# A change to a kernel

A Trainium2 kernel in raw Bass. Each change is traced through the code before it is run; then its result is given, and at the end why.

## The inputs

The reference program's inputs, by name, type and shape:

~~~text
L0_attn_hidden_states: float32 [4, 256, 512]
L0_attn_Wq: float32 [512, 512]
L0_attn_Wk: float32 [128, 512]
L0_attn_Wv: float32 [128, 512]
L0_attn_Wo: float32 [512, 512]
L0_ffn_w_gate: float32 [8, 170, 64]
L0_ffn_w_up: float32 [8, 170, 64]
L0_ffn_w_down: float32 [8, 64, 170]
L1_attn_Wq: float32 [512, 512]
L1_attn_Wk: float32 [512, 512]
L1_attn_Wv: float32 [512, 512]
L1_attn_Wo: float32 [512, 512]
L1_ffn_qweight: int32 [64, 512]
L1_ffn_qzeros: int32 [4, 64]
L1_ffn_scales: float16 [4, 512]
L1_ffn_g_idx: int32 [512]
L1_ffn_bias: float16 [512]
L2_attn_Wq: float32 [512, 512]
L2_attn_Wk: float32 [512, 128]
L2_attn_Wv: float32 [512, 128]
L2_attn_Wo: float32 [512, 512]
L2_ffn_w1: float32 [1792, 512]
L2_ffn_w1_scale: float32 [14, 4]
L2_ffn_w3: float32 [1792, 512]
L2_ffn_w3_scale: float32 [14, 4]
L2_ffn_w2: float32 [512, 1792]
L2_ffn_w2_scale: float32 [4, 14]
L3_attn_Wq: float32 [512, 512]
L3_attn_Wk: float32 [512, 128]
L3_attn_Wv: float32 [512, 128]
L3_attn_Wo: float32 [512, 512]
L3_ffn_U1: float32 [512, 128]
L3_ffn_V1: float32 [128, 2752]
L3_ffn_U2: float32 [1376, 128]
L3_ffn_V2: float32 [128, 512]
L3_ffn_b1: float32 [2752]
L3_ffn_b2: float32 [512]
~~~

## The kernel

This version passes the check below. Parts that the changes do not touch are left out, as marked.

~~~python
from contextlib import ExitStack
import concourse.bass as bass
import numpy as np
from concourse import mybir
F32 = mybir.dt.float32
F32R = mybir.dt.float32r
BF16 = mybir.dt.bfloat16
F16 = mybir.dt.float16
I32 = mybir.dt.int32
ALU = mybir.AluOpType
ACT = mybir.ActivationFunctionType
AX = mybir.AxisListType
P = 128
D = 512
KC = D // P
SEQS, SEQ = 4, 256
TILES = SEQS * SEQ // P
HEADS, HD = 32, 16
UNITS = 2 * SEQS
RUN = 2 * UNITS
UH = 16
GROUPS = UH // 4
# ... lines 23 to 37 left out
HC3 = 11
INTER3 = 1376
OCT = 8
HBUFS = {0: 4, 2: 4, 3: 5}
W2BUFS = 4
HIDDEN_CHUNKS = {0: HC0, 2: HC2, 3: HC3}
# ... lines 44 to 58 left out
def ternary_pieces():
    pieces, gate_up, down, steps = [], [], [], []
# ... lines 61 to 70 left out
    return pieces, gate_up, down, steps
# ... lines 72 to 79 left out
GROUP_SLOTS = {(8, 0): 0, (8, 1): 1, (9, 1): 2, (9, 3): 3}
TILE1_SLOTS = {(10, 3): 0, (11, 0): 1, (11, 1): 2, (11, 3): 3, (12, 0): 4, (12, 1): 5, (12, 3): 6, (13, 0): 7}
# ... lines 82 to 88 stand in the diff
CHUNK3_SLOTS = {(14, 1): 0, (14, 2): 1, (14, 3): 2, (15, 0): 3, (15, 1): 4, (15, 2): 5, (15, 3): 6}
CHUNKS3_EARLY = 7
# ... lines 91 to 97 left out
def context_bank(r, U):
    return 6 if U < RUN - 1 else (5, 4)[r]
# ... lines 100 to 121 left out
        self.sem = ctx.enter_context(nc.semaphore(name))
        self.per_layer = per_layer
    def at(self, layer, n):
        return self.sem, sum(self.per_layer[:layer]) + n
class Banks:
    def __init__(self, nc, ctx):
        self.ps = ctx.enter_context(nc.psum_tensor("bank", [P, 8, 512], F32))
# ... lines 129 to 133 left out
    def claim(self, key, bank, n=1):
        earlier = [self.emptied(k) for k in dict.fromkeys(self.holder[bank:bank + n]) if k is not None]
        self.where[key] = (bank, self.uses[bank], n)
        self.uses[bank] += 1
        self.holder[bank:bank + n] = [key] * n
        return self.tensor(key), earlier
    def tensor(self, key):
        bank, _, n = self.where[key]
        return self.ps[:, bank, :] if n == 1 else self.ps[:, bank:bank + n, :]
    def filled(self, key):
        bank, use, _ = self.where[key]
        return self.full[bank], use + 1
    def emptied(self, key):
        bank, use, _ = self.where[key]
        return self.free[bank], use + 1
    def fills(self, key):
        return self.full[self.where[key][0]]
    def empties(self, key):
        return self.free[self.where[key][0]]
def program(nc, a, out):
    ctx = ExitStack()
    with ctx:
# ... lines 156 to 160 left out
        def place(name, shape, dt, at=None):
            size = 2 if dt in (BF16, F16) else 4
            n = size
            for s in shape[1:]:
                n *= s
            n = (n + 31) // 32 * 32
            off = top[0] if at is None else at[0]
            t = nc.alloc_sbuf_tensor_at(name, shape, dt, offset=off)
            if at is None:
                top[0] += n
            else:
                at[0] += n
            names[name] = (off, n)
            return t
        def place_both(name, shape, at=None):
# ... lines 176 to 178 left out
        gate = place("gate", [P, TILES, D], F32)
        xn = [nc.alloc_sbuf_tensor_at(f"xn{i}", [P, D], F32, offset=names["gate"][0] + i * D * 4) for i in range(TILES)]
# ... lines 181 to 194 left out
        from_xT_hi, from_xT_lo = names["xT_hi"][0], names["xT_lo"][0]
# ... lines 196 to 198 left out
        WP = top[0]
        top[0] += 2 * KC * D * 4
        R = top[0]
# ... lines 202 to 220 left out
        at = [WA]
# ... lines 222 to 263 left out
        first = {"qstack": WP - R, "kstack": WP - R + 8192, "rope_cos": WP - R + 10240, "rope_sin": WP - R + 12800,
# ... lines 265 to 271 left out
        A = [attention_set(0, first, 0), attention_set(1, first, 0), attention_set(2, second, P), attention_set(3, second, P)]
# ... lines 273 to 282 left out
        silu, h_hi, h_whole, h_lo = {}, {}, {}, {}
# ... lines 284 to 289 left out
        at = [R]
# ... lines 291 to 297 left out
        at = [WP]
# ... lines 299 to 305 left out
        at = [from_xT_lo]
# ... lines 307 to 312 left out
        at = [from_xT_lo + 8192]
# ... lines 314 to 320 left out
        assert at[0] <= from_xT_lo + 16384
# ... lines 322 to 324 left out
        at = [from_zq]
        W1h = [place(f"W1h{i}", [P, D], F16, at) for i in range(2)]
        assert at[0] == from_xT_lo + 16384
        at = [R + after_first]
# ... lines 329 to 334 stand in the diff
        W2_hi, W2_whole, W2_lo = [], [], []
        for i, start in enumerate((WA + 12288, WP, R, R + 12288)):
# ... lines 337 to 342 left out
        shapes3 = {"U1": [P, KC, P], "U2": [P, HC3, P], "V2": [P, D], "V1": [P, 2, HC3, P]}
        W3_hi, W3_whole, W3_lo = {}, {}, {}
        at = [WB]
        for n in shapes3:
# ... lines 347 to 352 stand in the diff
            W3_hi[n] = place(f"{n}_hi", shapes3[n], F32R, at)
        PT_hi.append(place("PT_hi1", [P, 512], F32R, at))
        assert at[0] == WA + QKV_BYTES
        at = [R + 10240]
        PT_lo.append(place("PT_lo1", [P, 512], F32R, at))
        at = [R]
# ... lines 359 to 361 left out
        assert at[0] <= R + 8192
        at = [from_xT_hi]
# ... lines 364 to 369 stand in the diff
            name, chunks = splits3[i]
            return W[name][:, :, chunks, :] if name == "V1" else W[name][:]
        B = Banks(nc, ctx)
        x_in = [sem(f"x_loaded{i}") for i in range(SEQS)]
# ... lines 374 to 383 left out
        w2_in = [sem(f"ffn2_chunk_loaded{i}") for i in range(W2BUFS)]
        m_rows = [sem(f"max_rows_placed{i}") for i in range(2)]
        out_done = sem("output_stored")
        def mark(name, per_layer):
            return Mark(nc, ctx, name, per_layer)
# ... lines 389 to 406 left out
        w_high = mark("weights_high", [0, 0, 2 * HC2, len(splits3)])
        w_low = mark("weights_low", [0, 0, 2 * HC2, len(splits3)])
        h_high = mark("hidden_high", [2 * HC0, 0, 2 * HC2, 2 * HC3])
        h_low = mark("hidden_low", [2 * HC0, 0, 2 * HC2, 2 * HC3])
        h_used = mark("hidden_used", [2 * (HC0 - 1), 0, 2 * (HC2 - 1), 2 * (HC3 - 1)])
        pz_high = mark("low_rank_high", [0, 0, 0, 4])
# ... lines 413 to 418 stand in the diff
        wqkv_low = mark("wqkv_low", [KC, 0, KC, KC])
        wo_low = mark("wo_low", [KC, 0, KC, KC])
        ctxT_high = mark("context_high", [TILES, 0, TILES, TILES])
# ... lines 422 to 430 left out
        x_done = mark("x_updated", [TILES] * 4)
        def chunk_used(l, e):
            n, j = divmod(e, HIDDEN_CHUNKS[l])
            if j == HIDDEN_CHUNKS[l] - 1:
                return B.filled(("out", l, 4 * n + 3) if l != 3 else ("low2", n))
            return h_used.at(l, n * (HIDDEN_CHUNKS[l] - 1) + j + 1)
# ... lines 437 to 450 left out
        def _(pe):
            mm = nc.tensor.matmul
            passed = {}
            def claim(key, bank, n=1):
                ps, earlier = B.claim(key, bank, n)
                for emptied, value in earlier:
                    if passed.get(emptied, 0) < value:
                        pe.wait_ge(emptied, value)
                        passed[emptied] = value
                return ps
            def transposes(l, tiles, banks):
                for t in tiles:
                    key = ("xT", l, t)
                    ps = claim(key, banks[t % len(banks)])
                    pe.wait_ge(*xn_ready.at(l, t + 1))
                    for c in range(KC):
                        ins = nc.tensor.transpose(ps[:, c * P:(c + 1) * P], xn[t][:, c * P:(c + 1) * P], ident[:])
                    ins.then_inc(B.fills(key), 1)
# ... lines 469 to 471 left out
            def half_chunk(l, e, which, bank):
# ... lines 473 to 505 left out
            def down(l, e):
# ... lines 507 to 513 left out
                hh, hl = h_hi[l][e % HBUFS[l]], h_lo[l][e % HBUFS[l]]
# ... lines 515 to 585 left out
            def project(l, u, tau, bank):
                t, hh = 2 * (u // 2) + tau, u % 2
# ... lines 588 to 663 left out
            def turn_max(l, u, bank=None):
                key = ("mT", l, u)
                ps = claim(key, MAX_BANK[GQA[l]] if bank is None else bank)
                pe.wait_ge(*B.emptied(("S", l, u, GROUPS - 1, 1)))
# ... lines 668 to 685 left out
            def weigh_values(r, G, slot):
# ... lines 687 to 692 left out
                else:
                    pe.wait_ge(*B.emptied(("ST", l, u, g, 1)))
                for tau in range(2):
                    pe.wait_ge(*B.emptied(("qkv" if GQA[l] else "v", l, u, tau)))
                for kb in range(2):
                    q0 = kb * P if CAUSAL[l] else 0
                    for i in range(4):
                        kv = 2 * (i // 2) + g // 2 if GQA[l] else 8 * (i // 2) + 2 * g + i % 2
                        ins = mm(ps[32 * i:32 * i + 32, q0:SEQ], A[l].Vflat[u % 4][:, (kb * A[l].vh + kv) * CELL:(kb * A[l].vh + kv) * CELL + 32],
# ... lines 702 to 711 stand in the diff
                ins.then_inc(B.fills(key), 1)
            def turn_rows(l, b, tau, bank):
                key = ("ctxT", l, b, tau)
                ps = claim(key, bank)
                pe.wait_ge(*B.emptied(("ctx", l, 8 * b + 7)))
                for c in range(KC):
                    ins = nc.tensor.transpose(ps[:, c * P:(c + 1) * P], A[l].ctxr[b % 2][:, tau, c * P:(c + 1) * P], ident[:])
                ins.then_inc(B.fills(key), 1)
            def project_out(l, b, tau, bank):
# ... lines 721 to 727 left out
                pe.wait_ge(*B.emptied(("ctxT", l, b, tau)))
# ... lines 729 to 739 left out
            def slot(r, G):
# ... lines 741 to 791 left out
            def ffn0():
# ... lines 793 to 819 left out
                down(0, C - 1)
# ... lines 821 to 828 left out
                scores_rows(0, GROUPS, 0, (4, 2))
                scores_rows(0, GROUPS, 1, (0, 2))
# ... lines 831 to 844 stand in the diff
                        turn_keys(2, 0, 1, 3)
                    if C - 4 <= e < C - 1:
                        scores_rows(1, (3 * (e - C + 4)) // 2, (3 * (e - C + 4)) % 2, (2, 2))
# ... lines 848 to 870 stand in the diff
                    if e == C - 5:
# ... lines 872 to 877 left out
                down(2, C - 1)
# ... lines 879 to 881 left out
            def ffn3():
                last = RUN * GROUPS - 1
# ... lines 884 to 910 left out
            for G in range(RUN * GROUPS):
                slot(1, G)
            ffn3()
        @block.scalar
        def _(act):
            copy = ACT.Copy
            def empty(key, dst, src, func=copy, **kw):
                act.wait_ge(*B.filled(key))
                return nc.scalar.activation(dst, src, func, **kw)
# ... lines 920 to 925 stand in the diff
                    act.wait_ge(*B.filled(key))
                    ps = B.tensor(key).rearrange("p (c t) -> p c t", c=KC)
                    tok = slice(t * P, (t + 1) * P)
                    if l == 1:
                        nc.scalar.activation(xT_whole[:, :, tok], ps, copy).then_inc(B.empties(key), 1)
                    else:
                        nc.scalar.activation(xT_hi[:, :, tok], ps, copy).then_inc(xT_high.sem, 1)
            def round_source(i):
                act.wait_ge(*inverse_mean.at(0, min(i, 2) + 1))
                w = ternary_source(i)
                nc.scalar.activation(w, w, ACT.Identity, bias=rounder[:, 0:1],
                                     scale=tinv[:, min(i, 2):min(i, 2) + 1]).then_inc(tern_rounded.sem, 1)
# ... lines 938 to 944 stand in the diff
                if e >= 2:
                    act.wait_ge(*B.emptied(("up", l) + divmod(e - 2, HIDDEN_CHUNKS[l])))
                kw = {}
                if l == 0:
                    kw = {"scale": tscale[:, 0:1]}
# ... lines 950 to 955 stand in the diff
                    hidden_high(l, e - 1)
# ... lines 957 to 966 stand in the diff
                        act.wait_ge(*gated.at(l, t - 1))
                else:
                    dst = gate[:, t, :]
                nc.scalar.activation(dst, B.tensor(key), ACT.Silu, **kw).then_inc(B.empties(key), 1)
# ... lines 971 to 973 left out
            def split_tile1(t):
# ... lines 975 to 978 left out
                act.wait_ge(*B.emptied(("xT", 1, t)))
                nc.scalar.activation(x1_hi[t % 2][:], xT_whole[:, :, t * P:(t + 1) * P], copy).then_inc(x1_high.sem, 1)
            def wqkv_high_part(l, p):
# ... lines 982 to 984 left out
                nc.scalar.activation(hi, whole, copy).then_inc(wqkv_high.sem, 1)
            def wo_high_part(l, c):
# ... lines 987 to 989 left out
                nc.scalar.activation(hi, whole, copy).then_inc(wo_high.sem, 1)
            def low_rank_high(key, dst):
                act.wait_ge(*B.filled(key))
                nc.scalar.activation(dst, B.tensor(key), copy).then_inc(pz_high.sem, 1)
# ... lines 994 to 1022 left out
                take_stacks(0, 1, 0)
# ... lines 1024 to 1054 stand in the diff
                    if e == C - 4:
                        stack_high(2, 1, 0)
# ... lines 1057 to 1079 left out
            def bias2_high():
                act.wait_ge(ffn3_in[2], 16)
                nc.scalar.activation(b2_hi[:], b2_whole[:], copy).then_inc(bias_set.sem, 1)
# ... lines 1083 to 1122 left out
            def take_stacks(l, u, half):
                for tau in range(2):
                    key = ("qT", l, u, tau, half)
                    act.wait_ge(*B.filled(key))
                    nc.scalar.activation(A[l].qT[u % 2][:, 4 * half:4 * half + 4, tau * P:(tau + 1) * P],
                                         B.tensor(key).rearrange("p (a t) -> p a t", a=4), copy).then_inc(B.empties(key), 1)
            def exponentials(r, G, kb):
# ... lines 1130 to 1137 left out
                nc.scalar.activation(A[l].probs[gi % 2][kb][:, :, q0 - kb * A[l].probs1:].rearrange("p (b h) q -> p b h q", b=2),
                                     B.tensor(key)[:, :, 0:2 * nq].rearrange("p b (h q) -> p b h q", h=2),
                                     ACT.Exp, scale=0.25).then_inc(B.empties(key), 1)
            def take_pv(r, G):
# ... lines 1142 to 1144 left out
                nc.scalar.activation(A[l].pv[gi % 2][:], B.tensor(key)[:, 0:SEQ], copy).then_inc(B.empties(key), 1)
            def take_rows(l, b, tau):
                key = ("ctxT", l, b, tau)
                act.wait_ge(*B.filled(key))
                nc.scalar.activation(A[l].ctxT[tau][:].rearrange("p c t -> p (c t)"), B.tensor(key),
                                     copy).then_inc(ctxT_high.sem if GQA[l] else B.empties(key), 1)
            def slot(r, G):
# ... lines 1152 to 1162 left out
                if r == 0 and (U, g) in SPLIT1_SLOTS:
                    split_tile1(SPLIT1_SLOTS[U, g])
# ... lines 1165 to 1178 stand in the diff
                    take_rows(*n)
                if r == 0 and (U, g) in TILE1_SLOTS:
                    out_tile(1, TILE1_SLOTS[U, g])
# ... lines 1182 to 1204 left out
        def _(dve):
            v = nc.vector
            def row_statistics(l, b):
                for t in (2 * b, 2 * b + 1):
                    if l == 0:
                        dve.wait_ge(x_in[b], 16)
                    else:
                        dve.wait_ge(*x_done.at(l - 1, t + 1))
                    v.bn_stats(stats[:, t, :], x[:, t, :]).then_inc(ln_stat.sem, 1)
                for t in (2 * b, 2 * b + 1):
                    dve.wait_ge(*ln_stat.at(l, t + 1))
                    v.bn_aggr(moments[:, t, :], stats[:, t, :]).then_inc(ln_mom.sem, 1)
                dve.wait_ge(*ln_mom.at(l, 2 * b + 2))
                v.tensor_scalar(vareps[:, 2 * b:2 * b + 2], moments[:, 2 * b:2 * b + 2, 1], EPS, None,
                                ALU.add).then_inc(ln_var.sem, 1)
            def transposed_low(l, t):
                key = ("xT", l, t)
                tok = slice(t * P, (t + 1) * P)
                if l == 2 and t == 0:
                    dve.wait_ge(*B.filled(("out", 1, TILES - 1)))
                dve.wait_ge(*xT_high.at(l, t + 1))
                v.tensor_tensor(xT_lo[:, :, tok], B.tensor(key).rearrange("p (c t) -> p c t", c=KC),
                                xT_hi[:, :, tok].bitcast(F32), ALU.subtract).then_inc(B.empties(key), 1)
# ... lines 1228 to 1294 left out
            def dequantise(c):
# ... lines 1296 to 1298 left out
                v.tensor_tensor(W1f[:, c, :], W1n[:, c, :], B.tensor(kz)[:], ALU.subtract).then_inc(B.empties(kz), 1)
                dve.wait_ge(*B.emptied(kz))
# ... lines 1301 to 1303 left out
                v.tensor_tensor(W1h[c % 2][:], W1f[:, c, :], B.tensor(ks)[:], ALU.mult).then_inc(B.empties(ks), 1)
                dve.wait_ge(*B.emptied(ks))
                v.tensor_copy(W1[:, c, :], W1h[c % 2][:]).then_inc(deq_done.sem, 1)
            def split_tile1(t):
                dve.wait_ge(*x1_high.at(1, t + 1))
                v.tensor_tensor(x1_lo[t % 2][:], xT_whole[:, :, t * P:(t + 1) * P], x1_hi[t % 2][:].bitcast(F32),
                                ALU.subtract).then_inc(x1_low.sem, 1)
            def scale_weights(e):
                dve.wait_ge(w2_in[e % W2BUFS], 16 * (e // W2BUFS + 1))
                if e == 0:
                    dve.wait_ge(scales2_in, 16)
                w = W2_whole[e % W2BUFS][:]
                v.tensor_tensor(w, w, s2[:, e % HC2, :].unsqueeze(2).to_broadcast([P, 3 * KC, P]),
                                ALU.mult).then_inc(w_scaled.sem, 1)
            def hidden(l, e):
                n, j = divmod(e, HIDDEN_CHUNKS[l])
                key = ("up", l, n, j)
                dve.wait_ge(*B.emptied(("gate", l, n, j)))
                dve.wait_ge(*B.filled(key))
                if e >= HBUFS[l]:
                    dve.wait_ge(*chunk_used(l, e - HBUFS[l]))
                ps, h, gated_part = B.tensor(key), h_whole[l][e % HBUFS[l]][:], silu[l][e % 2][:]
                if l == 0:
                    ins = v.scalar_tensor_tensor(h, ps, tscale[:, 1:2], gated_part, ALU.mult, ALU.mult)
                elif l == 3:
                    ins = v.scalar_tensor_tensor(h, ps, b1[:, 1, j:j + 1], gated_part, ALU.add, ALU.mult)
                else:
                    ins = v.tensor_tensor(h, ps, gated_part, ALU.mult)
                ins.then_inc(B.empties(key), 1)
                if l != 3:
# ... lines 1334 to 1339 stand in the diff
            def store_rows(l, t):
                key = ("O", l, t // 2, t % 2)
                dve.wait_ge(*B.filled(key))
                v.tensor_copy(gate[:, t, :], B.tensor(key)).then_inc(B.empties(key), 1)
            def gate_rows(l, t):
                dve.wait_ge(*B.emptied(("O", l, t // 2, t % 2)))
                dve.wait_ge(*B.emptied(("out", l, t)))
                v.tensor_tensor(gate[:, t, :], gate[:, t, :], silu3[t % 2][:], ALU.mult).then_inc(gated.sem, 1)
                dve.wait_ge(*gated.at(l, t + 1))
                v.tensor_tensor(x[:, t, :], x[:, t, :], gate[:, t, :], ALU.add).then_inc(x_done.sem, 1)
            def wqkv_low_part(l, p):
                hi, whole, lo = wqkv_piece(l, p)
                dve.wait_ge(*wqkv_high.at(l, p + 1))
                v.tensor_tensor(lo, whole, hi.bitcast(F32), ALU.subtract).then_inc(wqkv_low.sem, 1)
            def ffn0():
# ... lines 1355 to 1387 left out
                rope(0, 2, 0)
# ... lines 1389 to 1391 left out
            def ffn2():
# ... lines 1393 to 1404 stand in the diff
                        take_key_stacks(2, 0, 1)
                    if C - 4 <= e < C - 1:
# ... lines 1407 to 1433 stand in the diff
                    if C - 4 <= e < C - 2:
                        row_max(1, (3 * (e - C + 4) + 2) // 2, (3 * (e - C + 4) + 2) % 2)
                rope(2, 2, 0)
# ... lines 1437 to 1439 left out
            def ffn3():
                last = RUN * GROUPS - 1
                for e in range(CHUNKS3_EARLY, 2 * HC3):
                    hidden(3, e)
# ... lines 1444 to 1460 left out
            def context_low(l, b, tau):
                key = ("ctxT", l, b, tau)
                dve.wait_ge(*ctxT_high.at(l, 2 * b + tau + 1))
                v.tensor_tensor(A[l].ctxT_lo[tau][:].rearrange("p c t -> p (c t)"), B.tensor(key),
                                A[l].ctxT[tau][:].bitcast(F32).rearrange("p c t -> p (c t)"),
                                ALU.subtract).then_inc(B.empties(key), 1)
            def rope(l, u, tau):
                i = 2 * u + tau
                dve.wait_ge(*B.emptied(("qkv", l, u, tau)))
                if earlier(l, u):
                    ll, n = earlier(l, u)[0], 2 * earlier(l, u)[1] + tau + 1
                    dve.wait_ge(*rope_done.at(ll, n))
                    dve.wait_ge(*stack_hi.at(ll, HI * n))
                    dve.wait_ge(*stack_lo.at(ll, 2 * n))
                src, tc, ts = A[l].qk[i % 2], A[l].rc[i % 2], A[l].rs[i % 2]
                half = HD // 2
                v.tensor_tensor(tc[:], src[:, 0:20, :], cosT[l][:, tau, :].unsqueeze(1).to_broadcast([P, 20, HD]),
                                ALU.mult).then_inc(rope_part.sem, 1)
                v.tensor_tensor(ts[:, :, 0:half], src[:, 0:20, half:HD],
                                sinT[l][:, tau, 0:half].unsqueeze(1).to_broadcast([P, 20, half]), ALU.mult).then_inc(rope_part.sem, 1)
                v.tensor_tensor(ts[:, :, half:HD], src[:, 0:20, 0:half],
                                sinT[l][:, tau, half:HD].unsqueeze(1).to_broadcast([P, 20, half]), ALU.mult).then_inc(rope_part.sem, 1)
                dve.wait_ge(*rope_part.at(l, 3 * (i + 1)))
                v.tensor_tensor(A[l].qkr[i % 2][:], tc[:], ts[:], ALU.add).then_inc(rope_done.sem, 1)
            def row_max(r, G, qb):
# ... lines 1486 to 1490 left out
                v.tensor_reduce(A[l].negmax[u % 2][:, qb, :].rearrange("p (b h) -> p b h", b=2)[:, :, 2 * g:2 * g + 2],
                                B.tensor(key)[:, :, 0:2 * nk].rearrange("p b (h k) -> p b h k", h=2),
                                AX.X, ALU.max, negate=True).then_inc(B.empties(key), 1)
            def take_key_stacks(l, u, half):
                key = ("kT", l, u, half)
                dve.wait_ge(*B.filled(key))
                if GQA[l]:
                    v.tensor_copy(A[l].kT[u % 2][:, A[l].key_step * half, :], B.tensor(key)[:, 0:SEQ]).then_inc(B.empties(key), 1)
                else:
                    n = A[l].kn // 2
                    dst = A[l].kT[u % 2][:, n * half:n * half + n, :]
                    v.tensor_copy(dst.rearrange("p s (t q) -> p t s q", t=2),
                                  B.tensor(key).rearrange("p t (s q) -> p t s q", s=n)).then_inc(B.empties(key), 1)
            def take_max(l, u):
                key = ("mT", l, u)
                dve.wait_ge(*B.filled(key))
                v.tensor_copy(A[l].negmaxT[u % 2][:], B.tensor(key)[0:UH, 0:SEQ]).then_inc(B.empties(key), 1)
            def context(r, G):
                l, gi = group(r, G)
                u, g = divmod(gi, GROUPS)
                b, hh = u // 2, u % 2
                key = ("ctx", l, gi)
                dve.wait_ge(*B.filled(key))
                ps = B.tensor(key)[:, 0:2 * P].rearrange("p (q i r) -> p q i r", q=2, i=4)
                if G >= 2:
                    dve.wait_ge(*B.emptied(("ctx", *group(r, G - 2))))
                v.reciprocal(A[l].recip[gi % 2][:], ps[:, :, :, HD]).then_inc(rs_ready.sem, 1)
                dve.wait_ge(*rs_ready.at(l, gi + 1))
                c0 = (UH * hh + 4 * g) * HD
                v.tensor_tensor(A[l].ctxr[b % 2][:, :, c0:c0 + 4 * HD].rearrange("p q (i d) -> p q i d", i=4), ps[:, :, :, 0:HD],
                                A[l].recip[gi % 2][:].unsqueeze(3).to_broadcast([P, 2, 4, HD]), ALU.mult).then_inc(B.empties(key), 1)
            def residual(l, b, tau):
                t = 2 * b + tau
# ... lines 1524 to 1530 stand in the diff
                U, g = divmod(G, GROUPS)
# ... lines 1532 to 1539 left out
                if r == 0 and (U, g) in SPLIT1_SLOTS:
                    split_tile1(SPLIT1_SLOTS[U, g])
# ... lines 1542 to 1555 stand in the diff
                    transposed_low(3, tile_turned(U, g))
                for n in rows_turned(r, U, g):
                    if GQA[n[0]]:
                        context_low(*n)
                for ll, b, tau in rows_projected(r, U, g):
# ... lines 1561 to 1563 left out
                    else:
                        residual(ll, b, tau)
                if g == 2 and U + 1 < RUN:
                    take_max(*unit(r, U + 1))
                if g == 0 and U + 2 < RUN and ROPE[unit(r, U + 2)[0]]:
                    rope(*unit(r, U + 2), 1)
                if g == 3 and U + 3 < RUN and ROPE[unit(r, U + 3)[0]]:
                    rope(*unit(r, U + 3), 0)
                if g == 3 and U % 2 == 1 and 3 <= U <= 9:
                    row_statistics(2 * r + 1, (U - 3) // 2)
# ... lines 1574 to 1576 left out
                    unpack(UNPACK_SLOTS[U, g])
                if r == 0 and (U, g) in STATS2_SLOTS:
# ... lines 1579 to 1584 stand in the diff
            v.memset(minus_half[:], -0.5).then_inc(ones_set.sem, 1)
            v.memset(rounder[:], ROUND).then_inc(ones_set.sem, 1)
            row_statistics(0, 0)
            row_statistics(0, 1)
            scale_rows(0, 0)
            row_statistics(0, 2)
# ... lines 1591 to 1593 left out
            row_statistics(0, 3)
# ... lines 1595 to 1610 left out
        def _(pool):
# ... lines 1612 to 1616 left out
            def weights_low(l, i):
# ... lines 1618 to 1622 left out
                gp.tensor_tensor(lo, whole, hi.bitcast(F32), ALU.subtract).then_inc(w_low.sem, 1)
            def hidden_low(e):
                pool.wait_ge(*h_high.at(3, e + 1))
# ... lines 1626 to 1649 left out
            def stack_low(l, u, tau):
# ... lines 1651 to 1658 left out
                gp.tensor_tensor(ks[:, :, 32:48], src[:, UH:UH + n, :], ks.bitcast(F32)[:, :, 0:16],
                                 ALU.subtract).then_inc(stack_lo.sem, 1)
            def cut_future(r, G):
                l, gi = group(r, G)
                u, g = divmod(gi, GROUPS)
                for kb in range(2):
                    pool.wait_ge(*B.emptied(("ST", l, u, g, kb)))
# ... lines 1666 to 1669 left out
            def slot(r, G):
# ... lines 1671 to 1695 left out
            def ffn2():
                C = 2 * HC2
                for e in range(3, C):
                    weights_low(2, e)
                    if e == 3:
                        inverse_deviation(2, SEQS - 1)
# ... lines 1702 to 1710 stand in the diff
                stack_low(2, 1, 1)
            def ffn3():
                for e in range(CHUNKS3_EARLY, 2 * HC3):
                    hidden_low(e - 1)
                    if e == CHUNKS3_EARLY + 2:
                        pool.wait_ge(*bias_set.at(3, 1))
                        gp.memset(ones_row[:].bitcast(F32), 1.0).then_inc(bias_set.sem, 1)
                        gp.tensor_tensor(b2_lo[:], b2_whole[:], b2_hi[:].bitcast(F32), ALU.subtract).then_inc(bias_set.sem, 1)
                hidden_low(2 * HC3 - 1)
# ... lines 1720 to 1724 left out
            pool.wait_ge(*B.filled(("up", 0, 1, 4)))
# ... lines 1726 to 1736 left out
        def _(sp):
            xv = a["x"].rearrange("(t p) d -> p t d", p=P)
            def load(dst, src, s):
                sp.dma_start(dst, src).then_inc(s, 16)
# ... lines 1741 to 1754 left out
            def load_chunk(e):
                if e >= W2BUFS:
                    sp.wait_ge(*chunk_used(2, e - W2BUFS))
                load(W2_whole[e % W2BUFS][:], a["w123"][:, e % HC2], w2_in[e % W2BUFS])
            def place_maxima(r, U):
                l, u = unit(r, U)
                sp.wait_ge(*B.emptied(("mT", l, u)))
# ... lines 1762 to 1767 left out
            sp.wait_ge(*B.filled(("out", 0, TILES - 1)))
            load(Wo_whole[0][:], a["Wo0"], wo_in)
            for U in range(RUN):
                place_maxima(0, U)
                if U in (4, 5):
                    sp.wait_ge(*B.filled(("qkv", 0, U + 2, 1)))
# ... lines 1774 to 1778 left out
                if U == 10:
                    sp.wait_ge(*B.filled(("O", 0, SEQS - 1, 1)))
                    load(Wo_whole[0][:], a["Wo1"], wo_in)
                    load(s2[:], a["w123s"], scales2_in)
                if U == 13:
                    sp.wait_ge(*B.filled(("v", 1, UNITS - 1, 1)))
                    load_chunk(0)
                if U == 14:
                    sp.wait_ge(*B.filled(("kT", 1, UNITS - 1, 1)))
                    load_chunk(1)
            sp.wait_ge(*B.filled(("ST", 1, UNITS - 2, GROUPS - 1, 1)))
            load_chunk(2)
            sp.wait_ge(*B.filled(("ST", 1, UNITS - 1, GROUPS - 1, 1)))
            load_chunk(3)
            sp.wait_ge(*x_done.at(1, TILES))
            for e in range(W2BUFS, 2 * HC2):
                load_chunk(e)
                if e < W2BUFS + 2:
                    hh = e - W2BUFS
                    load(Wqkv_whole[2][hh][:], a["Wqkv2"][:, :, hh, :], qkv_in[2][hh])
            sp.wait_ge(*chunk_used(2, 2 * HC2 - 3))
            load(Wo_whole[1][:], a["Wo2"], wo_in)
            for U in range(RUN):
                place_maxima(1, U)
                if U == 0:
                    sp.wait_ge(*B.filled(("out", 2, TILES - 1)))
                    for hh in range(2):
                        load(Wqkv_whole[3][hh][:], a["Wqkv3"][:, :, hh, :], qkv_in[3][hh])
                if U == 5:
                    sp.wait_ge(*B.filled(("qkv", 2, UNITS - 1, 1)))
                    for dst, name in [(W3_whole[n], n) for n in ("U1", "U2", "V2")] + [(b1, "b1")]:
                        load(dst[:], a[name], ffn3_in[0])
                if U == 10:
                    sp.wait_ge(*B.filled(("O", 2, SEQS - 1, 1)))
                    load(Wo_whole[1][:], a["Wo3"], wo_in)
                if U == 13:
                    sp.wait_ge(*B.filled(("qkv", 3, UNITS - 1, 1)))
                    load(W3_whole["V1"][:], a["V1"], ffn3_in[1])
            sp.wait_ge(*B.filled(("ST", 3, UNITS - 1, GROUPS - 1, 1)))
            load(b2_whole[:], a["b2"], ffn3_in[2])
            ov = out.rearrange("(t p) d -> p t d", p=P)
            for t in range(TILES):
                sp.wait_ge(*x_done.at(LAYERS - 1, t + 1))
                sp.dma_start(ov[:, t:t + 1, :], x[:, t:t + 1, :]).then_inc(out_done, 16)
            sp.wait_ge(out_done, 16 * TILES)
# ... lines 1824 to 1871 left out
    for name, key in (("Wg0", "w_gate"), ("Wu0", "w_up")):
# ... lines 1873 to 1921 left out
~~~

## The check

Each version is built for the chip and then run in the instruction-level simulator with its race detector on. The run must end, and the outputs must be finite and agree with the reference within bounds. A version can fail by a data race, a semaphore race, a deadlock, NaN or inf, wrong values, a read of memory that it has not written, or a refusal by the build. The simulator fills memory that was never written with NaN and refuses most reads of bytes that still belong to an earlier tile.

## Change 1, to the kernel above

~~~diff
--- before.py
+++ after.py
@@ -82,7 +82,7 @@
 SPLIT1_SLOTS = {(10, 2): 0, (10, 3): 1, (11, 0): 2, (11, 2): 3, (11, 3): 4, (12, 0): 5, (12, 2): 6, (12, 3): 7}
 TURN2_SLOTS = {(13, 1): 0, (13, 3): 1, (14, 1): 2, (14, 2): 3}
 WEIGHTS2_SLOTS = {(13, 2): 0, (14, 2): 1, (15, 1): 2}
-PART2_SLOTS = {(14, 3): (0, 0), (15, 0): (0, 1), (15, 1): (1, 0), (15, 2): (1, 1)}
+PART2_SLOTS = {(14, 3): (0, 0), (15, 0): (0, 1), (15, 1): (1, 0), (15, 2): (1, 1), (15, 3): (2, 0)}
 HIDDEN2_SLOTS = {(15, 0): 0, (15, 2): 1}
 CHUNKS2_EARLY = 2
 LOW3_SLOTS = {(13, 1): 0, (13, 3): 1}
@@ -329,6 +329,8 @@
         bias1 = place("bias1", [1, D], F16, at)
         ones16 = place("ones16", [1, P], F16, at)
         assert at[0] <= R + 102496
+        at = [R + first["ctxT_lo"]]
+        tanh1 = [place(f"tanh1_{i}", [P, D], F32, at) for i in range(2)]
         at = [R + 102496]
         s2 = place("block_scales", [P, HC2, 3 * KC], F32, at)
         assert at[0] <= SBUF_END
@@ -347,6 +349,7 @@
             if n == "V1":
                 PT_hi, PT_lo = [place("PT_hi0", [P, 512], F32R, at)], [place("PT_lo0", [P, 512], F32R, at)]
                 b1 = place("b1", [P, 2, HC3], F32, at)
+                b1_half = place("b1_half", [P, HC3], F32, at)
                 assert at[0] <= WB + QKV_BYTES
                 at = [WA]
             W3_whole[n], W3_lo[n] = place_both(f"{n}_lo", shapes3[n], at)
@@ -364,6 +367,8 @@
         ZT_hi, ZT_lo = ([place(f"ZT_{n}{i}", [P, 512], F32R, at) for i in range(2)] for n in ("hi", "lo"))
         silu3 = [place(f"silu3_{i}", [P, D], F32, at) for i in range(2)]
         assert at[0] <= from_xT_lo
+        at = [from_xT_lo]
+        half3 = [place(f"half3_{i}", [P, 512], F32, at) for i in range(2)]
         splits3 = [("U1", slice(None)), ("U2", slice(None)), ("V2", slice(None)),
                    ("V1", slice(0, 4)), ("V1", slice(4, 8)), ("V1", slice(8, HC3))]
         def part3(W, i):
@@ -413,6 +418,9 @@
         x1_high = mark("x1_high", [0, TILES, 0, 0])
         x1_low = mark("x1_low", [0, TILES, 0, 0])
         gated = mark("output_rows_gated", [0, 0, 0, TILES])
+        tanh_done = mark("tanh_done", [0, TILES, CHUNKS2_EARLY, CHUNKS3_EARLY])
+        b1_halved = mark("b1_halved", [0, 0, 0, 1])
+        gate_formed = mark("gate_formed", [0, 0, 0, CHUNKS3_EARLY])
         bias_set = mark("bias2_parts", [0, 0, 0, 3])
         wqkv_high = mark("wqkv_high", [KC, 0, KC, KC])
         wo_high = mark("wo_high", [KC, 0, KC, KC])
@@ -702,10 +710,10 @@
                                  A[l].probs[gi % 2][kb][:, i, q0 - kb * A[l].probs1:],
                                  start=(kb == 0), stop=(kb == 1))
                 ins.then_inc(B.fills(key), 1)
-            def turn_context(r, G, slot):
+            def turn_context(r, G, slot, bank=None):
                 l, gi = group(r, G)
                 key = ("ctx", l, gi)
-                ps = claim(key, context_bank(r, slot // GROUPS))
+                ps = claim(key, context_bank(r, slot // GROUPS) if bank is None else bank)
                 pe.wait_ge(*B.emptied(("PV", l, gi)))
                 for qb in range(2):
                     ins = nc.tensor.transpose(ps[:, qb * P:(qb + 1) * P], A[l].pv[gi % 2][:, qb * P:(qb + 1) * P], ident[:])
@@ -831,14 +839,21 @@
             def ffn2():
                 last = RUN * GROUPS - 1
                 C = 2 * HC2
+                half_chunk(2, CHUNKS2_EARLY, 1, 0)
                 weigh_values(0, last, last)
                 turn_context(0, last - 1, last)
-                transposes(2, (4, 5), banks=(2, 3))
-                for e in range(CHUNKS2_EARLY, C):
+                turn_context(0, last, last, 2)
+                down(2, 0)
+                turn_rows(1, SEQS - 1, 0, 3)
+                turn_rows(1, SEQS - 1, 1, 2)
+                down(2, 1)
+                project_out(1, SEQS - 1, 0, 3)
+                project_out(1, SEQS - 1, 1, 2)
+                for e in range(CHUNKS2_EARLY + 1, C):
                     half_chunk(2, e, 0, 0)
-                    if e == C - 8:
+                    if e == C - 10:
                         project(2, 0, 0, bank=2)
-                    if e == C - 7:
+                    if e == C - 9:
                         project(2, 1, 0, bank=2)
                     if e == C - 5:
                         turn_keys(2, 0, 0, 2)
@@ -848,23 +863,18 @@
                     if e == C - 1:
                         turn_max(2, 0, 3)
                     half_chunk(2, e, 1, 0)
-                    if e == C - 8:
+                    if e == C - 10:
                         project(2, 0, 1, bank=3)
-                    if e == C - 7:
+                    if e == C - 9:
                         project(2, 1, 1, bank=3)
                     if C - 4 <= e < C - 1:
                         scores_rows(1, (3 * (e - C + 4) + 1) // 2, (3 * (e - C + 4) + 1) % 2, (2, 2))
                     if e == C - 1:
                         project(2, 2, 1, bank=2)
-                    if e == CHUNKS2_EARLY:
-                        turn_context(0, last, last)
-                        for tau in range(2):
-                            turn_rows(1, SEQS - 1, tau, 6 + tau)
-                        for tau in range(2):
-                            project_out(1, SEQS - 1, tau, 6 + tau)
-                        down(2, 0)
                     down(2, e - 1)
-                    if e == 5:
+                    if e == CHUNKS2_EARLY + 1:
+                        transposes(2, (4, 5), banks=(2, 3))
+                    if e == CHUNKS2_EARLY + 3:
                         transposes(2, (6, 7), banks=(2, 3))
                     if e == C - 6:
                         turn_queries(2, 0, 0, 2)
@@ -920,6 +930,8 @@
             def split3(i):
                 act.wait_ge(ffn3_in[0 if i < 3 else 1], 16 * LOADS3[0 if i < 3 else 1])
                 nc.scalar.activation(part3(W3_hi, i), part3(W3_whole, i), copy).then_inc(w_high.sem, 1)
+                if i == 0:
+                    nc.scalar.activation(b1_half[:], b1[:, 0, :], copy, scale=0.5).then_inc(b1_halved.sem, 1)
             def transposes(l, tiles):
                 for t in tiles:
                     key = ("xT", l, t)
@@ -938,7 +950,7 @@
             def weights_high(e):
                 act.wait_ge(*w_scaled.at(2, e + 1))
                 nc.scalar.activation(W2_hi[e % W2BUFS][:], W2_whole[e % W2BUFS][:], copy).then_inc(w_high.sem, 1)
-            def hidden(l, e):
+            def gate_silu(l, e):
                 n, j = divmod(e, HIDDEN_CHUNKS[l])
                 key = ("gate", l, n, j)
                 act.wait_ge(*B.filled(key))
@@ -950,6 +962,8 @@
                 if l == 3:
                     kw = {"bias": b1[:, 0, j:j + 1]}
                 nc.scalar.activation(silu[l][e % 2][:], B.tensor(key), ACT.Silu, **kw).then_inc(B.empties(key), 1)
+            def hidden(l, e):
+                gate_silu(l, e)
                 if l != 3:
                     hidden_high(l, e)
                 elif e > 0:
@@ -957,10 +971,29 @@
             def hidden_high(l, e):
                 act.wait_ge(*B.emptied(("up", l) + divmod(e, HIDDEN_CHUNKS[l])))
                 nc.scalar.activation(h_hi[l][e % HBUFS[l]][:], h_whole[l][e % HBUFS[l]][:], copy).then_inc(h_high.sem, 1)
+            def gate_tanh(l, e):
+                n, j = divmod(e, HIDDEN_CHUNKS[l])
+                key = ("gate", l, n, j)
+                act.wait_ge(*B.filled(key))
+                if e >= 2:
+                    act.wait_ge(*B.emptied(("up", l) + divmod(e - 2, HIDDEN_CHUNKS[l])))
+                if l == 3:
+                    act.wait_ge(*b1_halved.at(3, 1))
+                    nc.scalar.activation(silu[l][e % 2][:], B.tensor(key), ACT.Tanh, bias=b1_half[:, j:j + 1],
+                                         scale=0.5).then_inc(tanh_done.sem, 1)
+                    nc.scalar.activation(half3[e % 2][:], B.tensor(key), ACT.Identity, bias=b1_half[:, j:j + 1],
+                                         scale=0.5).then_inc(B.empties(key), 1)
+                else:
+                    nc.scalar.activation(silu[l][e % 2][:], B.tensor(key), ACT.Tanh, scale=0.5).then_inc(tanh_done.sem, 1)
             def out_tile(l, t):
                 key = ("out", l, t)
                 act.wait_ge(*B.filled(key))
                 kw = {"scale": tscale[:, 2:3]} if l == 0 else {}
+                if l == 1:
+                    if t >= 2:
+                        act.wait_ge(*B.emptied(("out", l, t - 2)))
+                    nc.scalar.activation(tanh1[t % 2][:], B.tensor(key), ACT.Tanh, scale=0.5).then_inc(tanh_done.sem, 1)
+                    return
                 if l == 3:
                     dst = silu3[t % 2][:]
                     if t >= 2:
@@ -1024,31 +1057,34 @@
             def ffn2():
                 C = 2 * HC2
                 take_pv(0, RUN * GROUPS - 1)
-                transposes(2, (4, 5))
-                for e in range(CHUNKS2_EARLY, C):
-                    if e > CHUNKS2_EARLY and e + 2 < C:
+                gate_silu(2, CHUNKS2_EARLY)
+                for tau in range(2):
+                    take_rows(1, SEQS - 1, tau)
+                weights_high(CHUNKS2_EARLY + 1)
+                hidden_high(2, CHUNKS2_EARLY)
+                weights_high(CHUNKS2_EARLY + 2)
+                for e in range(CHUNKS2_EARLY + 1, C):
+                    if e + 2 < C:
                         weights_high(e + 2)
                     hidden(2, e)
-                    if e == CHUNKS2_EARLY:
-                        weights_high(3)
-                        for tau in range(2):
-                            take_rows(1, SEQS - 1, tau)
-                        weights_high(4)
-                    if e == 5:
+                    if e == CHUNKS2_EARLY + 1:
+                        transposes(2, (4, 5))
+                    if e == CHUNKS2_EARLY + 3:
                         transposes(2, (6, 7))
                     if e == HC2:
                         out_tiles(2, 0)
                     if HC2 < e <= HC2 + 4:
                         wqkv_high_part(2, e - HC2 - 1)
-                    if e == C - 8:
+                    if e == C - 10:
                         take_projection(2, 0, 0)
                         take_projection(2, 0, 1)
-                    if e == C - 7:
+                    if e == C - 9:
                         stack_high(2, 0, 0)
                         take_projection(2, 1, 0)
-                    if e == C - 6:
+                    if e == C - 8:
                         stack_high(2, 0, 1)
                         take_projection(2, 1, 1)
+                    if e == C - 6:
                         take_stacks(2, 0, 0)
                     if e == C - 5:
                         take_stacks(2, 0, 1)
@@ -1165,14 +1201,17 @@
                 if r == 0 and (U, g) in WEIGHTS2_SLOTS:
                     weights_high(WEIGHTS2_SLOTS[U, g])
                 if r == 0 and (U, g) in HIDDEN2_SLOTS:
-                    hidden(2, HIDDEN2_SLOTS[U, g])
+                    gate_tanh(2, HIDDEN2_SLOTS[U, g])
+                    hidden_high(2, HIDDEN2_SLOTS[U, g])
                 if U == 1:
                     wo_high_part(2 * r, g)
                 if r == 1 and (U, g) in LOW3_SLOTS:
                     n = LOW3_SLOTS[U, g]
                     low_rank_high(("low", n), PT_hi[n][:])
                 if r == 1 and (U, g) in CHUNK3_SLOTS:
-                    hidden(3, CHUNK3_SLOTS[U, g])
+                    gate_tanh(3, CHUNK3_SLOTS[U, g])
+                    if CHUNK3_SLOTS[U, g] > 0:
+                        hidden_high(3, CHUNK3_SLOTS[U, g] - 1)
                 if tile_turned(U, g) is not None:
                     transposes(2 * r + 1, (tile_turned(U, g),))
                 for n in rows_turned(r, U, g):
@@ -1334,6 +1373,34 @@
                     dve.wait_ge(*h_high.at(l, e + 1))
                     v.tensor_tensor(h_lo[l][e % HBUFS[l]][:], h, h_hi[l][e % HBUFS[l]][:].bitcast(F32),
                                     ALU.subtract).then_inc(h_low.sem, 1)
+            def hidden_tanh(l, e):
+                n, j = divmod(e, HIDDEN_CHUNKS[l])
+                gk, key = ("gate", l, n, j), ("up", l, n, j)
+                h, t = h_whole[l][e % HBUFS[l]][:], silu[l][e % 2][:]
+                dve.wait_ge(*tanh_done.at(l, e + 1))
+                if l == 2:
+                    v.scalar_tensor_tensor(t, t, 1.0, B.tensor(gk), ALU.add, ALU.mult).then_inc(B.empties(gk), 1)
+                    dve.wait_ge(*B.emptied(gk))
+                else:
+                    dve.wait_ge(*B.emptied(gk))
+                    v.scalar_tensor_tensor(t, t, 1.0, half3[e % 2][:], ALU.add, ALU.mult).then_inc(gate_formed.sem, 1)
+                    dve.wait_ge(*gate_formed.at(3, e + 1))
+                dve.wait_ge(*B.filled(key))
+                if e >= HBUFS[l]:
+                    dve.wait_ge(*chunk_used(l, e - HBUFS[l]))
+                if l == 2:
+                    v.scalar_tensor_tensor(h, B.tensor(key), 0.5, t, ALU.mult, ALU.mult).then_inc(B.empties(key), 1)
+                    dve.wait_ge(*h_high.at(l, e + 1))
+                    v.tensor_tensor(h_lo[l][e % HBUFS[l]][:], h, h_hi[l][e % HBUFS[l]][:].bitcast(F32),
+                                    ALU.subtract).then_inc(h_low.sem, 1)
+                else:
+                    v.scalar_tensor_tensor(h, B.tensor(key), b1[:, 1, j:j + 1], t, ALU.add,
+                                           ALU.mult).then_inc(B.empties(key), 1)
+            def gate_tile1(t):
+                key = ("out", 1, t)
+                dve.wait_ge(*tanh_done.at(1, t + 1))
+                v.scalar_tensor_tensor(gate[:, t, :], tanh1[t % 2][:], 1.0, B.tensor(key), ALU.add,
+                                       ALU.mult).then_inc(B.empties(key), 1)
             def low_rank_low(i, key, high, dst):
                 dve.wait_ge(*pz_high.at(3, i + 1))
                 v.tensor_tensor(dst, B.tensor(key), high.bitcast(F32), ALU.subtract).then_inc(B.empties(key), 1)
@@ -1393,12 +1460,17 @@
                 last = RUN * GROUPS - 1
                 C = 2 * HC2
                 context(0, last - 1)
-                transposed_low(2, 4)
-                transposed_low(2, 5)
-                for e in range(CHUNKS2_EARLY, C):
-                    if e > CHUNKS2_EARLY and e + 2 < C:
+                context(0, last)
+                scale_weights(CHUNKS2_EARLY + 1)
+                hidden(2, CHUNKS2_EARLY)
+                scale_weights(CHUNKS2_EARLY + 2)
+                for tau in range(2):
+                    residual(1, SEQS - 1, tau)
+                row_statistics(2, SEQS - 1)
+                for e in range(CHUNKS2_EARLY + 1, C):
+                    if e + 2 < C:
                         scale_weights(e + 2)
-                    if e == C - 7:
+                    if e == C - 9:
                         rope(2, 0, 0)
                     if e == C - 5:
                         take_key_stacks(2, 0, 0)
@@ -1407,27 +1479,21 @@
                         row_max(1, (3 * (e - C + 4)) // 2, (3 * (e - C + 4)) % 2)
                     if e == C - 1:
                         take_max(2, 0)
-                    if e == CHUNKS2_EARLY:
-                        scale_weights(3)
                     hidden(2, e)
-                    if e == CHUNKS2_EARLY:
-                        context(0, last)
-                        for tau in range(2):
-                            residual(1, SEQS - 1, tau)
-                        scale_weights(4)
-                        row_statistics(2, SEQS - 1)
                     if e == CHUNKS2_EARLY + 1:
                         scale_rows(2, SEQS - 1)
-                    if e == 5:
+                        transposed_low(2, 4)
+                        transposed_low(2, 5)
+                    if e == CHUNKS2_EARLY + 3:
                         transposed_low(2, 6)
                         transposed_low(2, 7)
                     if HC2 < e <= HC2 + 4:
                         wqkv_low_part(2, e - HC2 - 1)
+                    if e == C - 9:
+                        rope(2, 0, 1)
+                    if e == C - 8:
+                        rope(2, 1, 0)
                     if e == C - 7:
-                        rope(2, 0, 1)
-                    if e == C - 6:
-                        rope(2, 1, 0)
-                    if e == C - 5:
                         rope(2, 1, 1)
                     if C - 4 <= e < C - 1:
                         row_max(1, (3 * (e - C + 4) + 1) // 2, (3 * (e - C + 4) + 1) % 2)
@@ -1524,7 +1590,12 @@
                 key = ("O", l, b, tau)
                 dve.wait_ge(*B.filled(key))
                 dve.wait_ge(*B.emptied(("out", l, t)))
-                v.tensor_tensor(A[l].ctxr[b % 2][:, tau, :], B.tensor(key), gate[:, t, :], ALU.mult).then_inc(B.empties(key), 1)
+                if l == 1:
+                    v.scalar_tensor_tensor(A[l].ctxr[b % 2][:, tau, :], B.tensor(key), 0.5, gate[:, t, :], ALU.mult,
+                                           ALU.mult).then_inc(B.empties(key), 1)
+                else:
+                    v.tensor_tensor(A[l].ctxr[b % 2][:, tau, :], B.tensor(key), gate[:, t, :],
+                                    ALU.mult).then_inc(B.empties(key), 1)
                 dve.wait_ge(*B.emptied(key))
                 v.tensor_tensor(x[:, t, :], x[:, t, :], A[l].ctxr[b % 2][:, tau, :], ALU.add).then_inc(x_done.sem, 1)
             def slot(r, G):
@@ -1542,14 +1613,14 @@
                 if r == 0 and (U, g) in WEIGHTS2_SLOTS:
                     scale_weights(WEIGHTS2_SLOTS[U, g])
                 if r == 0 and (U, g) in HIDDEN2_SLOTS:
-                    hidden(2, HIDDEN2_SLOTS[U, g])
+                    hidden_tanh(2, HIDDEN2_SLOTS[U, g])
                 if G >= 2:
                     context(r, G - 2)
                 if r == 1 and (U, g) in LOW3_SLOTS:
                     n = LOW3_SLOTS[U, g]
                     low_rank_low(n, ("low", n), PT_hi[n][:], PT_lo[n][:])
                 if r == 1 and (U, g) in CHUNK3_SLOTS:
-                    hidden(3, CHUNK3_SLOTS[U, g])
+                    hidden_tanh(3, CHUNK3_SLOTS[U, g])
                 if r == 0 and (U, g) in GROUP_SLOTS:
                     dequantise(GROUP_SLOTS[U, g])
                 if r == 1 and tile_turned(U, g) is not None:
@@ -1579,6 +1650,8 @@
                     row_statistics(2, STATS2_SLOTS[U, g])
                 if r == 0 and (U, g) in SCALE2_SLOTS:
                     scale_rows(2, SCALE2_SLOTS[U, g])
+                if r == 0 and (U, g) in TILE1_SLOTS:
+                    gate_tile1(TILE1_SLOTS[U, g])
                 if r == 0 and (U, g) in TURN2_SLOTS:
                     transposed_low(2, TURN2_SLOTS[U, g])
             v.memset(ones[:], 1.0).then_inc(ones_set.sem, 1)
@@ -1702,9 +1775,9 @@
                     if e == 8:
                         pool.wait_ge(*x_done.at(1, TILES))
                         set_pads(2)
-                    if e == C - 5:
+                    if e == C - 7:
                         stack_low(2, 0, 0)
-                    if e == C - 4:
+                    if e == C - 6:
                         stack_low(2, 0, 1)
                     if e == C - 2:
                         stack_low(2, 1, 0)
~~~

### Trace

1. Hunks in order.
- PART2_SLOTS gains (15,3): (2,0), the gate half of chunk 2.
- tanh1 (2 × 2048 B) is placed at R + first["ctxT_lo"], b1_half after b1 in WB, and half3 (2 × 2048 B) at from_xT_lo.
- New marks are tanh_done, b1_halved and gate_formed.
- turn_context takes an optional bank.
- PE ffn2 has a new prelude. Its loop starts at 3, and projections move from C-8/C-7 to C-10/C-9.
- ACT: split3(0) writes b1_half; hidden is split into gate_silu and hidden_high; gate_tanh is new; out_tile(1) writes tanh1; the ffn2 order changes.
- DVE: hidden_tanh and gate_tile1 are new, the ffn2 order changes, and residual(1) carries 0.5.
- Pool: stack_low(2,0,·) moves two chunks earlier.

2. Is the arithmetic equal to SiLU? silu(g) = (g/2)(1 + tanh(g/2)).
- Layer 2: t = (tanh+1)·g, then `B.tensor(key), 0.5, t, ALU.mult, ALU.mult`, which is equal.
- Layer 3: half3 = 0.5·g + b/2, and tanh has the same argument, so it is equal.
- Layer 1: gate = (tanh+1)·out, and residual multiplies by 0.5 only for l == 1. The layer 0 path is unchanged.

Each new DVE operation has at most one PSUM tensor input, which the Trainium skill's PSUM page allows.

3. Does b1_half fit? In WA, V1 takes 2 × 11264 B and PT_hi1 takes 2048 B, which is 24576 B and is asserted equal to QKV_BYTES. In WB, U1 takes 4096, U2 11264, V2 4096, the two PT tiles 4096, b1 96 and b1_half 64, so 23712 B. `assert at[0] <= WB + QKV_BYTES` holds. The writer is split3(0), after the ffn3_in[0] wait. Readers wait on `b1_halved.at(3, 1)`.

4. tanh_done counts are [0, 8, 2, 7]. Layer 1 increments eight times from TILE1_SLOTS, layer 2 twice from HIDDEN2_SLOTS and layer 3 seven times from CHUNK3_SLOTS. For layer 2, e = 1, DVE waits for 8 + 2 = 10. For layer 3, e = 0, it waits for 11. The values agree with ACT's order.

5. Are tanh1 and half3 reused safely? ACT waits `B.emptied(("out", l, t - 2))` before rewriting tanh1[t % 2], and gate_tile1 raises that after its read. half3[e % 2] is rewritten only after up(e-2) is emptied, which follows gate_formed. The other occupants of these addresses are partly in omitted lines, so that part stays open.

6. ffn2 prelude on PE:
- half_chunk(2,2,1,0), weigh_values(0,63,63), then turn_context(0,62,63) in context_bank(0,15) = 5.
- turn_context(0,63,63,2) in bank 2.
- down(2,0), turn_rows into banks 3 and 2, down(2,1), project_out into banks 3 and 2.

ACT runs take_pv(0,63), gate_silu(2,2) and both take_rows, then weights_high(3), hidden_high(2,2) and weights_high(4). DVE runs context 62 and context 63, whose PE inputs come from the first items. turn_rows needs ctx 31 of layer 1 emptied, which is context(0,63). No cycle appears among these items.

7. DVE prelude, next items: `scale_weights(CHUNKS2_EARLY + 1)` is chunk 3. Its wait is w2_in[3] ≥ 16·(0+1) = 16. SP gives that after `B.filled(("ST", 1, UNITS - 1, GROUPS - 1, 1))` and load_chunk(3), which has no chunk_used wait since 3 < W2BUFS. It passes. hidden(2,2) waits for gate 2 emptied, up 2 filled and h_high 3. ACT reaches hidden_high(2,2) after weights_high(3), which waits for w_scaled 4, already raised. It passes.

8. The next DVE item is `scale_weights(CHUNKS2_EARLY + 2)`, chunk 4. e % W2BUFS = 0 and e // W2BUFS + 1 = 2, so `dve.wait_ge(w2_in[0], 32)`. Who supplies the second 16? load_chunk(0) at U == 13 gave the first. The second is load_chunk(4), the first trip of `for e in range(W2BUFS, 2 * HC2)`. Immediately before that loop SP runs `sp.wait_ge(*x_done.at(1, TILES))`, which is the value 8 + 8 = 16.

9. Who raises x_done to 16? For layer 1 only residual does, once per tile: `v.tensor_tensor(x[:, t, :], ...).then_inc(x_done.sem, 1)`. Tiles 6 and 7 belong to residual(1, SEQS-1, 0) and residual(1, SEQS-1, 1). In the new DVE order these stand in `for tau in range(2): residual(1, SEQS - 1, tau)`, after scale_weights(4). The removed block had both residual calls first and then `scale_weights(4)`.

Could a slot have run residual(1,3,·) earlier? Its input O(1,3,tau) comes from project_out(1, SEQS-1, ·), which PE issues only in ffn2. So x_done is at most 14 when DVE stands at the wait.

10. The cycle is therefore:
- DVE waits for w2_in[0] ≥ 32.
- That needs SP's load_chunk(4).
- SP waits for x_done ≥ 16.
- That needs two DVE instructions behind the waiting one on the same queue.

Could another load raise w2_in[0]? Only load_chunk increments it, with e % 4 == 0, and before the loop that is chunk 0 alone. A DMA gives 16, so the semaphore stays at 16. The program order on DVE and SP is fixed, so no timing opens the cycle. ACT then stops at weights_high(4), waiting for w_scaled 5. PE can finish project_out, but its O tiles are never consumed.

11. Remaining places. project(2,1,0) at C-9 needs high and low weight parts made after chunks up to HC2+4. Whether those come early enough turns on HC2 and on waits in omitted lines, so it stays open. gate_tile1 at the end of a slot frees the out bank later than ACT did, and the bank choice is also omitted. Pool's stack_low moves with stack_high, from C-5/C-4 to C-7/C-6, two chunks after ACT's C-9/C-8, which is consistent.

12. Weighing. The address reuse and the earlier projections are only possible faults. The cycle of steps 8 to 10 closes on printed lines alone and is met on every schedule, at the start of ffn2, before any output is stored. The forecast is that the run stops with DVE on w2_in[0] and SP on x_done.

Verdict before the run: it deadlocks (chance of passing: 3 in 100).

### Result

The version deadlocked.

~~~text
DeadlockException: Deadlock detected!
simulate(): machine quiescent with 20 timeline(s) still parked — deadlock:
  core 0 I-12141: parked on SemWait { wait: SyncWait { sync_type: semaphore, id: 164, ant_name: Some("weights_scaled"), wait_mode: sem_ge_imm, wait_value: Some(5), wait_reg: None }, receive_overhead_ns: 8 }
  core 0 I-14924: parked on SemWait { wait: SyncWait { sync_type: semaphore, id: 141, ant_name: Some("ffn2_chunk_loaded0"), wait_mode: sem_ge_imm, wait_value: Some(32), wait_reg: None }, receive_overhead_ns: 7 }
  core 0 I-16715: parked on SemWait { wait: SyncWait { sync_type: semaphore, id: 152, ant_name: Some("row_variance"), wait_mode: sem_ge_imm, wait_value: Some(12), wait_reg: None }, receive_overhead_ns: 35 }
[cut]
~~~

## Trying a fix

Steps 8 to 10 found this fault: `ffn2_chunk_loaded0` at 32 is the Vector queue in `scale_weights(4)`, `weights_scaled` at 5 is ACT in `weights_high(4)`, and `row_variance` at 12 awaits `row_statistics(2, 3)`. The remaining lines are cut. Both residuals must precede `scale_weights(4)`.

~~~diff
--- before.py
+++ after.py
@@ -1464,7 +1464,7 @@
                 scale_weights(CHUNKS2_EARLY + 1)
                 hidden(2, CHUNKS2_EARLY)
-                scale_weights(CHUNKS2_EARLY + 2)
                 for tau in range(2):
                     residual(1, SEQS - 1, tau)
+                scale_weights(CHUNKS2_EARLY + 2)
                 row_statistics(2, SEQS - 1)
                 for e in range(CHUNKS2_EARLY + 1, C):
~~~

The residuals need only O tiles, whose `ctxT` rows ACT takes before `weights_high(3)`. They raise `x_done` to 16, SP loads chunk 4, and `scale_weights(4)` passes. No count or address changes. The remaining risk lies in code the stop hid: projections at C-10 and C-9 against weight parts made through HC2+4, and the reuse of `xT_lo` by `half3`. Both rest partly on omitted lines, so passing is likely but not certain. Chance of passing: 82 in 100.

The patched version passed the check.

The run confirms the swap, with the whole change in place, though not on a chip. It restores the residuals' lead over `scale_weights(4)`; the intended order between them is given up. "Both residuals must precede" holds while SP's `x_done` wait stands ahead of chunk 4; moving that wait is another place to mend. "Need only O tiles" omits `B.emptied(("out", l, t))`, which `gate_tile1` raises in the earlier slots of the same queue. The `row_variance` reading rests on left-out counts.

## Why change 1 failed

The deciding rule comes from the code: an instruction behind an unmet wait on the same queue cannot raise the value which that wait needs, even when the value passes through another queue first.

The kernel before the change had the same SP wait, but both residuals ran before `scale_weights(4)`, and that order protected these lines. A chip would hang too; the Trainium skill's page on debugging hangs names unsatisfiable semaphore waits as a cause.

The trace in hindsight. The forecast of a deadlock was right, and steps 8 to 10 decided it.

Step 3's byte sum of 23712 and its limit of 24576 rest on the left-out `place_both`. Step 9's claim that no slot issues the last `project_out` rests on the left-out `rows_projected`, so step 12's "on printed lines alone" says slightly too much; the message and the patched run bear the claim out.

The address reuse left open in step 5, and the earlier projections and later bank release left open in step 11, are also in the patched version, so the check found no fault there. That rests on the simulator alone. SP's wait, forecast in step 12, is not in the printed excerpt.

To carry over. When work is reordered on one engine, take each wait moved ahead of other instructions, find which queue supplies its value, and check whether that queue, or one that it waits for in turn, first waits for something now behind the moved wait. Here the link ran through a load queue whose code the change did not touch.
